# A change to a kernel

A Trainium2 kernel in Tile. Each change is traced through the code before it is run; then its result is given, and at the end why.

## The inputs

From the reference program:

~~~python
kernel_name = 'mk_conv_preact_d4_conv_nhwc16_321fe6'
~~~

The reference program's inputs, by name, type and shape:

~~~text
x: float32 [1024, 16, 16, 16]
L0_conv_core0: float32 [1, 16, 16, 16]
L0_conv_core1: float32 [16, 16, 16, 16]
L0_conv_core2: float32 [16, 16, 16, 1]
L1_conv_conv1_w: float32 [16, 1, 3, 3]
L1_conv_conv1_b: float32 [16]
L1_conv_conv2_w: float32 [16, 1, 3, 3]
L1_conv_conv2_b: float32 [16]
L1_conv_fc0_w: float32 [128, 48]
L1_conv_fc0_b: float32 [128]
L1_conv_fc1_w: float32 [16, 128]
L1_conv_fc1_b: float32 [16]
L2_conv_filters: float32 [3, 3, 16, 16]
L2_conv_bias: float32 [16]
L3_conv_conv1_w: float32 [16, 1, 3, 3]
L3_conv_conv1_b: float32 [16]
L3_conv_conv2_w: float32 [16, 1, 3, 3]
L3_conv_conv2_b: float32 [16]
L3_conv_fc0_w: float32 [128, 48]
L3_conv_fc0_b: float32 [128]
L3_conv_fc1_w: float32 [16, 128]
L3_conv_fc1_b: float32 [16]
~~~

## The kernel

This version passes the check below. Parts that the changes do not touch are left out, as marked.

~~~python
from collections import defaultdict
from contextlib import ExitStack
import concourse.bass as bass
import concourse.tile as tile
from concourse import mybir
from concourse._compat import with_exitstack
from concourse.masks import make_identity
F32 = mybir.dt.float32
BF16 = mybir.dt.bfloat16
AF = mybir.ActivationFunctionType
ALU = mybir.AluOpType
AX = mybir.AxisListType
ENG = mybir.EngineType
ORDERED = {ENG.PE, ENG.DVE, ENG.Activation, ENG.Pool}
PSUM = bass.MemoryType.PSUM
B, S, C = 1024, 16, 16
P = 128
NB = 512
NCH = B // NB
NL = 32
HID = 128
GN_EPS = 1e-5
ALIVE = 0.1
TERMS = [
# ... lines 25 to 34 left out
XPATS = [(0, 1), (2, None), (None, 0), (1, 2)]
# ... lines 36 to 45 left out
    tiles = defaultdict(lambda: [None, None])
# ... lines 47 to 50 left out
TRIPLES = [
# ... lines 52 to 56 left out
NSLOT = 24
def triple(wo):
    k, w = divmod(3 * wo, S)
    if w >= S - 2:
        n = 2 if w == S - 1 else 3
        return n, 12 + 3 * n
    return w % 2, 6 * k + 3 * (w % 2)
def channel(q, k, g):
    return 12 * q + 3 * ((k - g) % 4) + k
@with_exitstack
def conv_preact_kernel(ctx: ExitStack, tc: tile.TileContext, a: dict, out: bass.AP):
    nc = tc.nc
    V, A, G, T = nc.vector, nc.scalar, nc.gpsimd, nc.tensor
    ctx.enter_context(tc.manual_schedule(engines=ORDERED))
    const = ctx.enter_context(tc.tile_pool(name="const", bufs=1))
    big = ctx.enter_context(tc.tile_pool(name="big", bufs=1))
    dram = ctx.enter_context(tc.tile_pool(name="dram", bufs=1, space=bass.MemoryType.DRAM))
    XN = [big.tile([P, NL, NB], F32, tag=f"xn{i}", name=f"xn{i}") for i in range(2)]
    xf = [
        [dram.tile([8, 4, P, NB], F32, tag=f"xf{l}_{n}", name=f"xf{l}_{n}") for n in range(NCH)]
# ... lines 77 to 79 left out
    def stage(es, sb, ps):
        for key, sizes, kw in (("sb", sb, {}), ("ps", ps, {"space": PSUM})):
            p = es.enter_context(
                tc.tile_pool(name=f"{key}{len(pool)}", bufs=1, reuse_waits="tile", **kw)
            )
            pool[key] = p, sizes
        pool[len(pool)] = None
    def work(shape, tag, name, dt=F32):
        p, sizes = pool["sb"]
        return p.tile(shape, dt, tag=tag, name=name, bufs=sizes[tag])
    def bank(shape, tag, name):
        p, sizes = pool["ps"]
        return p.tile(shape, F32, tag=tag, name=name, bufs=sizes[tag])
    def psum(shape, name):
        return bank(shape, shared[0], name)
    flip, on_vector, shared = [0], [False], ["m"]
    def evac(dst, src):
        flip[0] ^= 1
        if flip[0] and not on_vector[0]:
            A.copy(dst, src)
        else:
            V.tensor_copy(dst, src)
    ident = const.tile([P, P], F32, tag="ident", name="ident")
    make_identity(nc, ident)
    def cst(name, shape, dt=F32):
        return const.tile(shape, dt, tag=name, name=name)
# ... lines 106 to 125 left out
        rows = slice(64 * hf, 64 * hf + 64)
# ... lines 127 to 160 left out
    def nca_weights(pre, room):
        L = {}
        fz = dram.tile([3, S + 2, HID], F32, tag=pre + "fz", name=pre + "fz")
        L["wy"] = wy = dram.tile([3, 4, 2, S, NSLOT, HID], F32, tag=pre + "wy", name=pre + "wy")
        L["pack"] = dram.tile([P, 833], F32, tag=pre + "pk", name=pre + "pk")
        flat = room.rearrange("p n b -> p (n b)")
        def tmp(rows, line, lo, n):
            return flat[0:rows, NB * line + lo : NB * line + lo + n]
        fc0n, fc1n = tmp(HID, 0, 0, 48), tmp(16, 0, 64, HID)
# ... lines 170 to 198 left out
        def dense0():
            pt = psum([16, 3, HID], pre + "pt")
            for s in range(3):
                T.transpose(pt[:, s], fc0n[:, 16 * s : 16 * s + 16], ident)
            evac(fc0t, pt.rearrange("p s k -> p (s k)"))
            nc.sync.dma_start(
                fz[:, 1 : S + 1].rearrange("s h k -> h s k"), fc0t.rearrange("p (s k) -> p s k", s=3)
            )
            nc.sync.dma_start(fz[:, 0], zero[0:3])
            nc.sync.dma_start(fz[:, S + 1], zero[0:3])
        def bias_lines():
            pf = psum([48, 3 * HID], pre + "pf")
            T.matmul(pf, ones, fc0t, start=True, stop=True)
            V.tensor_scalar(fcb, pf, cb, None, ALU.mult)
        def bias_rows():
            pb = psum([HID, 256], pre + "pb")
            for s in range(3):
                T.matmul(
                    pb, fcb[:, HID * s : HID * s + HID], ind[:, s], start=s == 0, stop=s == 2
                )
            V.tensor_scalar(pk[:, 512:768], pb, b0, None, ALU.add)
        def dense1():
            pt = psum([P, 16], pre + "pt1")
            T.transpose(pt, fc1n, ident[0:16, 0:16])
            V.memset(pk[:, 768:832], 0.0)
            for par in range(2):
                evac(pk[:, 768 + 48 * par : 784 + 48 * par], pt)
        def xpats():
            xw = pk[:, 0:512].rearrange("p (n k) -> p n k", n=4)
            V.memset(xw, 0.0)
            for n, pat in enumerate(XPATS):
                for v, s in enumerate(pat):
                    if s is not None:
                        nc.sync.dma_start(xw[16 * v : 16 * v + 16, n], fz[s, 1 : S + 1])
            for g in range(1, 4):
                nc.sync.dma_start(xw[32 * g : 32 * g + 32], xw[0:32])
            nc.sync.dma_start(L["pack"], pk)
# ... lines 236 to 252 left out
        def order():
# ... lines 254 to 263 left out
            for n, pats in enumerate(TRIPLES):
                for i, pat in enumerate(pats):
                    for v in range(2):
                        if pat[v] is None:
                            for s in slots(n, i):
                                nc.sync.dma_start(
                                    wy.rearrange("q g v h s k -> v s (q g) h k")[v, s],
                                    zero[0:12].unsqueeze(1).broadcast_to([12, S, HID]),
                                )
        def slots(n, i):
            return [6 * k + 3 * n + i for k in range(3)] if n < 2 else [12 + 3 * n + i]
        def fold(n):
            def go():
                for f in range(2):
                    uses = []
                    for m, pats in enumerate(TRIPLES):
                        for i, pat in enumerate(pats):
                            over = m == 2 and i > 0 or m == 3 and i > 1
                            if over == bool(f):
                                for v in range(2):
                                    if pat[v] == n:
                                        ks = range(3) if m < 2 else [m - 2]
                                        uses += zip(ks, slots(m, i), [v] * 3)
                    if not uses:
                        continue
                    e = fold_e[f]
                    for a2 in range(2):
                        pe = psum([P, NB], pre + "pe")
                        for hh in range(2):
                            h0 = NB * (2 * hh + a2)
                            T.matmul(
                                pe[64 * hh : 64 * hh + 36], tp[:, n, f], fs[:, h0 : h0 + NB],
                                start=True, stop=True,
                            )
                        for hh in range(2):
                            rows = slice(64 * hh, 64 * hh + 36)
                            evac(e[rows, NB * a2 : NB * a2 + NB], pe[rows])
                    for k, s, v in uses:
                        for hh in range(2):
                            r0 = 64 * hh + 12 * k
                            nc.sync.dma_start(
                                wy.rearrange("q g v h s k -> v s (q g) h k")[
                                    v, s, :, 8 * hh : 8 * hh + 8
                                ],
                                e[r0 : r0 + 12].rearrange("p (h k) -> p h k", h=8),
                            )
            return go
        steps = [inputs, 8, dense0, 4, bias_lines, 4, bias_rows, dense1, xpats, taps, 8, order, 4]
        return L, steps + [x for n in range(len(TERMS)) for x in (fold(n), 10)]
    conv = {}
    def conv_weights(room):
        fw = cst("fw", [P, 3, 4, C, 2])
        hw = cst("hw", [P, 3, C, 2])
        b2 = conv["b2"] = cst("b2", [P, 1])
        fn = room[:, 0:384].rearrange("p (y w o) -> p y w o", y=3, w=8)
        hn = cst("hn", [P, 3, C])
        V.memset(room[:, 0:384], 0.0)
        V.memset(hn, 0.0)
        V.memset(hw, 0.0)
        f = a["L2_conv_filters"]
        with nc.allow_non_contiguous_dma(reason="weights"):
            for w in range(8):
                for kw in range(3):
                    if 0 <= w + kw - 1 < 8:
                        wi = w + kw - 1
                        nc.sync.dma_start(
                            fn[32 * (wi // 2) + wi % 2 : 32 * (wi // 2) + 32 : 2, :, w],
                            f[:, kw].rearrange("y i o -> i y o"),
                        )
            nc.sync.dma_start(hn[0:32:2], f[:, 2].rearrange("y i o -> i y o"))
            nc.sync.dma_start(hn[97:128:2], f[:, 0].rearrange("y i o -> i y o"))
            for m in range(4):
                for v in range(2):
                    nc.sync.dma_start(
                        b2[32 * m + v : 32 * m + 32 : 2], a["L2_conv_bias"].unsqueeze(1)
                    )
        def spread():
            for y in range(3):
                V.tensor_copy(fw[:, y], fn[:, y].rearrange("p (w v) o -> p w o v", v=2))
            V.tensor_copy(hw[0:32, :, :, 1], hn[0:32])
            V.tensor_copy(hw[96:128, :, :, 0], hn[96:128])
        conv["fw"] = fw.rearrange("p y w o v -> p y (w o v)")
        conv["hw"] = hw.rearrange("p y o v -> p y (o v)")
        conv["spread"] = spread
    g_dram = dram.tile([S, 16, S, 256], F32, tag="g_dram", name="g_dram")
    w_dram = dram.tile([NL, 2, P, 16 * P], F32, tag="w_dram", name="w_dram")
    c_dram = dram.tile([16, 256], F32, tag="c_dram", name="c_dram")
    def train_setup(room):
        flat = room.rearrange("p n b -> p (n b)")
        c0 = flat[0:16, 14336:14592].rearrange("p (i o) -> p i o", o=S)
        c0n = flat[:, 0:32].rearrange("p (t k) -> p t k", t=2)
        c2 = flat[0:16, 512:768]
        c1n = flat[:, 1024:1536].rearrange("p (t f) -> p t f", t=2)
        nc.sync.dma_start(
            c1n,
            a["L0_conv_core1"].rearrange("k o i q -> (k o) (i q)").rearrange("(t p) f -> p t f", p=P),
        )
        nc.sync.dma_start(c2, a["L0_conv_core2"].rearrange("r o i k -> r (o i k)"))
        nc.sync.dma_start(
            c0n, a["L0_conv_core0"].rearrange("r o i k -> (r o i) k").rearrange("(t p) k -> p t k", p=P)
        )
        c1t = flat[0:16, 2048:6144].rearrange("p (t i m) -> p t i m", t=2, i=S)
        for t in range(2):
            for i2 in range(0, S, 4):
                pt = psum([16, 4, P], "pc1")
                for j in range(4):
                    T.transpose(pt[:, j], c1n[:, t, 16 * (i2 + j) : 16 * (i2 + j) + 16], ident)
                evac(c1t[:, t, i2 : i2 + 4], pt)
        for t in range(2):
            g = flat[:, 6144 + 4096 * t : 10240 + 4096 * t].rearrange("p (o j i) -> p o j i", o=S, j=S)
            for i2 in range(0, S, 2):
                pg = psum([P, 2, S, S], "pg")
                for j in range(2):
                    T.matmul(pg[:, j], c1t[:, t, i2 + j], c2, start=True, stop=True)
                evac(g[:, :, i2 : i2 + 2, :].rearrange("p o j i -> p j o i"), pg)
            nc.sync.dma_start(
                g_dram[:, 8 * t : 8 * t + 8].rearrange("o k q f -> (k q) o f"),
                g.rearrange("p o j i -> p o (j i)"),
            )
        pt = psum([16, 2, P], "pc0")
        for t in range(2):
            T.transpose(pt[:, t], c0n[:, t], ident)
        for t in range(2):
            evac(
                c0[:, :, 8 * t : 8 * t + 8].rearrange("p i o -> p o i"),
                pt[:, t].rearrange("p (o i) -> p o i", i=S),
            )
        nc.sync.dma_start(c_dram, c0.rearrange("p i o -> p (i o)"))
    def line_sum(parts, name, own):
        st = {}
        def first():
            if own:
                st["t"] = parts[0]()
                return add(parts[1])()
            st["t"] = work([P, 2, NB], "t4", name)
            V.tensor_tensor(st["t"], parts[0](), parts[1](), ALU.add)
        def add(p):
            return lambda: V.tensor_tensor(st["t"], st["t"], p(), ALU.add)
        def last():
            st["s"] = work([P, NB], "s", name + "s")
            V.tensor_tensor(st["s"], st["t"][:, 0], st["t"][:, 1], ALU.add)
        return st, [(1.2, first)] + [(1.2, add(p)) for p in parts[2:]] + [(0.8, last)]
    def squares(X, l0, n, on_act):
        def piece(l):
            def go():
                q = work([P, 2, NB], "t4", "sq")
                if on_act:
                    A.activation(q, X[:, l : l + 2], AF.Square)
                else:
                    V.tensor_tensor(q, X[:, l : l + 2], X[:, l : l + 2], ALU.mult)
                return q
            return go
        return [piece(l) for l in range(l0, l0 + n, 2)]
    def each(X, l0, n, m, op):
        def piece(l):
            def go():
                part = X[:, l : l + 2]
                V.tensor_tensor(part, part, m().unsqueeze(1).broadcast_to([P, 2, NB]), op)
            return (1.2, go)
        return [piece(l) for l in range(l0, l0 + n, 2)]
    def held(st):
        def copy():
            st["m"] = work([P, NB], "s", "m")
            A.copy(st["m"], st["p"])
        return [1, copy, 1]
    def rstd(st):
        def root():
            st["t"] = work([P, NB], "s", "t")
            A.activation(st["t"], st["ve"], AF.Sqrt)
        def newton():
            ve, t = st["ve"], st["t"]
            r = st["r"] = work([P, NB], "n", "r")
            V.reciprocal(r, t)
            V.tensor_tensor(t, r, r, ALU.mult)
            V.tensor_tensor(t, t, ve, ALU.mult)
            V.tensor_scalar(t, t, -0.5, 1.5, ALU.mult, ALU.add)
            V.tensor_tensor(r, r, t, ALU.mult)
        return [2, root, 3, (6, newton)]
    def norm_lines(X, gm, on_act=True):
        parts = [lambda l=l: X[:, l : l + 2] for l in range(0, NL, 2)]
        s1, steps = line_sum(parts, "s1", False)
        s2, more = line_sum(squares(X, 0, NL, on_act), "s2", True)
        st = {}
        def mean():
            st["p"] = psum([P, NB], "pmean")
            T.matmul(st["p"], gm, s1["s"], start=True, stop=True)
        def var():
            st["v"] = psum([P, NB], "pvar")
            T.matmul(st["v"], gm, s2["s"], start=True, stop=True)
        def keep():
            st["ve"] = work([P, NB], "n", "ve")
            V.tensor_scalar(st["ve"], st["v"], GN_EPS, None, ALU.add)
        steps = steps + [2, mean] + held(st) + each(X, 0, NL, lambda: st["m"], ALU.subtract)
        steps += more + [2, var, 1, keep] + rstd(st)
        return steps + each(X, 0, NL, lambda: st["r"], ALU.mult)
    def norm_cw(X, on_act):
        steps, st = [], {}
        for q in range(4):
            l0 = 8 * q
            parts = [lambda l=l: X[:, l : l + 2] for l in range(l0, l0 + 8, 2)]
            s1, more1 = line_sum(parts, "s1", False)
            s2, more2 = line_sum(squares(X, l0, 8, on_act), "s2", True)
            def mean(q=q, s1=s1):
                st["p"] = psum([P, NB], "pmean")
                T.matmul(st["p"], gm_cw, s1["s"], start=True, stop=True)
            def var(q=q, s2=s2):
                st["v"] = psum([P, NB], "pvar")
                rows = slice(32 * q, 32 * q + 32)
                T.matmul(
                    st["v"][rows], gv_cw.rearrange("p f j -> p (f j)"), s2["s"],
                    start=True, stop=True,
                )
            def keep(q=q):
                if q == 0:
                    st["ve"] = work([P, NB], "n", "ve")
                rows = slice(32 * q, 32 * q + 32)
                V.tensor_scalar(st["ve"][rows], st["v"][rows], GN_EPS, None, ALU.add)
            steps += more1 + [2, mean] + held(st) + each(X, l0, 8, lambda: st["m"], ALU.subtract)
            steps += more2 + [2, var, 1, keep]
        def spread(q):
            def go():
                st["p"] = psum([P, NB], "pr")
                rows = slice(32 * q, 32 * q + 32)
                T.matmul(st["p"], sel[rows], st["r"][rows], start=True, stop=True)
            return go
        steps += rstd(st) + [4]
        for q in range(4):
            steps += [spread(q)] + held(st) + each(X, 8 * q, 8, lambda: st["m"], ALU.mult)
        return steps
    def load_wc(X, src):
        return [
            lambda wh=wh, h=h: nc.sync.dma_start(X[:, 16 * wh + h : 16 * wh + h + 2], rows_wc(src, wh, h, 2))
            for wh in range(2)
            for h in range(0, S, 2)
        ]
    def load_cw(X, src):
        return [
            lambda q=q, w=w: nc.sync.dma_start(
                X[:, 8 * q + w : 8 * q + w + 2], src[w : w + 2, q].rearrange("w p b -> p w b")
            )
            for q in range(4)
            for w in range(0, 8, 2)
        ]
    def tile_cw(t, i):
        return t[i % 8, i // 8]
    def rows_wc(t, wh, h, n=1):
        t = t[4 * wh : 4 * wh + 4].rearrange("w q (c h) b -> (w q c) h b", h=S)
        return t[:, h : h + n]
    def rows_in(t, w):
        return t[w // 2].rearrange("q (c v h) b -> v (q c) h b", v=2, h=S)[w % 2]
    def input_steps(X, n):
        steps = []
        def load(h, xs):
            for bg in range(4):
                b0 = n * NB + bg * P
                x = work([P, 4, S, C], "xi", "xin")
                nc.sync.dma_start(
                    x.rearrange("p h w c -> p (h w c)"),
                    a["x"][b0 : b0 + P, h : h + 4].rearrange("b h w c -> b (h w c)"),
                )
                xs.append(x)
        def turn(h, j, wh, xs):
            pt = psum([P, 4, P], "ptin")
            for bg in range(4):
                T.transpose(
                    pt[:, bg], xs[bg][:, j, 8 * wh : 8 * wh + 8].rearrange("p w c -> p (w c)"), ident
                )
            evac(X[:, 16 * wh + h + j], pt.rearrange("p g b -> p (g b)"))
        for h in range(0, S, 4):
            xs = []
            steps += [lambda h=h, xs=xs: load(h, xs), 8]
            for j in range(4):
                for wh in range(2):
                    steps.append(lambda h=h, j=j, wh=wh, xs=xs: turn(h, j, wh, xs))
        for w in range(S):
            steps.append(
                lambda w=w: nc.sync.dma_start(
                    rows_in(xf[0][n], w),
                    X[16 * (w % 8) : 16 * (w % 8) + 16, 16 * (w // 8) : 16 * (w // 8) + 16],
                )
            )
        return steps
    def output_steps(n):
        steps = []
        def load(h, st):
            st["x"] = work([P, 2, NB], "xs", "xs")
            st["o"] = work([P, 4, 2, P], "xo", "xo")
            for w in range(S):
                nc.sync.dma_start(
                    st["x"][16 * (w % 8) : 16 * (w % 8) + 16, w // 8], rows_in(xf[4][n], w)[:, h]
                )
        def turn(bg, st):
            pt = psum([P, 2, P], "ptout")
            for wh in range(2):
                T.transpose(pt[:, wh], st["x"][:, wh, bg * P : bg * P + P], ident)
            evac(st["o"][:, bg], pt)
        def store(h, st):
            nc.sync.dma_start(
                out[n * NB : n * NB + NB, h].rearrange("(g b) w c -> b g (w c)", g=4),
                st["o"].rearrange("p g w c -> p g (w c)"),
            )
# ... lines 565 to 573 left out
    def layer_train(X, n):
        st = {}
        def gload(i):
            q, w2 = divmod(i, 8)
            g = st["g", i // 2] = work([P, 4, 256], "gq", "gq")
            for r in range(4):
                nc.sync.dma_start(
                    g[32 * r : 32 * r + 16], g_dram[4 * q + r, :, 2 * w2 : 2 * w2 + 4]
                )
        def wload(i, ih):
            w = st["w", i, ih] = work([P, S, 4, 2, S], "w", "w")
            if n > 0:
                nc.sync.dma_start(w.rearrange("p i c v o -> p (i c v o)"), w_dram[i, ih])
        def build(i, ih):
# ... lines 588 to 600 left out
            nc.sync.dma_start(w_dram[i, ih], w.rearrange("p i c v o -> p (i c v o)"))
        def fetch(i):
            st["r", i] = work([P, NB], "r", "res0")
            nc.sync.dma_start(st["r", i], tile_cw(xf[0][n], i))
        def prepare(i, k):
            if i >= NL:
                return
            if n > 0:
                if k in (0, 4):
                    wload(i, k // 4)
                return
            if k == 0 and i % 2 == 1 and i + 1 < NL:
                gload(i + 1)
            if k in (0, 4):
                build(i, k // 4)
        def start():
            if n == 0:
                st["c0"] = work([P, 256], "c0", "c0")
                for r in range(4):
                    nc.sync.dma_start(st["c0"][32 * r : 32 * r + 16], c_dram)
                gload(0)
            for k in range(8):
                prepare(0, k)
            fetch(0)
        def piece(i, k):
            def go():
                if k == 0:
                    st["po"] = bank([P, NB], "o", "po0")
                po = st["po"]
                for j in range(4 * k, 4 * k + 4):
                    ih, i1 = divmod(j, S)
                    T.matmul(
                        po, st["w", i, ih][:, i1].rearrange("p c v o -> p (c v o)"),
                        X[:, 16 * ih + i1], start=j == 0, stop=j == NL - 1,
                    )
                prepare(i + 1, k)
                if k == 0 and i + 1 < NL:
                    fetch(i + 1)
                if k == 7:
                    r = st["r", i]
                    V.tensor_tensor(r, r, po, ALU.add)
                    nc.sync.dma_start(tile_cw(xf[1][n], i), r)
            return go
        return start, [piece(i, k) for i in range(NL) for k in range(8)]
    def layer_conv(X, n):
        st = {}
        def start():
            fetch(0)
        def fetch(h):
            for wh in range(2):
                r = st["r", wh, h] = work([P, NB], "r", "res2")
                nc.sync.dma_start(r.unsqueeze(1), rows_wc(xf[2][n], wh, h))
        def pieces(h):
            ys = [y for y in range(3) if 0 <= h + y - 1 < S]
            def inner(y):
                for wh in range(2):
                    T.matmul(
                        st["po", h][wh], conv["fw"][:, y], X[:, 16 * wh + h + y - 1],
                        start=y == ys[0], stop=y == ys[-1],
                    )
            def first():
                if h + 1 < S:
                    fetch(h + 1)
                st["po", h] = [bank([P, NB], "o", "po2") for _ in range(2)]
                inner(ys[0])
            def across():
                for y in ys[1:-1]:
                    inner(y)
                for y in ys:
                    for wh in range(2):
                        rows, cols = (slice(0, 32), slice(96, 128))[:: 1 - 2 * wh]
                        T.matmul(
                            st["po", h][wh][cols], conv["hw"][rows, y],
                            X[rows, 16 * (1 - wh) + h + y - 1], start=False, stop=False,
                        )
                if h > 0:
                    finish(h - 1)
            def last():
                inner(ys[-1])
                if h == S - 1:
                    finish(h)
            return [first, across, last]
        def finish(h):
            for wh in range(2):
                r = st["r", wh, h]
                V.scalar_tensor_tensor(r, st["po", h][wh], conv["b2"], r, ALU.add, ALU.add)
                nc.sync.dma_start(rows_wc(xf[3][n], wh, h), r.unsqueeze(1))
        return start, [x for h in range(S) for x in pieces(h)]
    def layer_nca(X, n, l, L, xo=None):
        st = {}
        quads = [(q, w2, v) for q in range(4) for w2 in range(8) for v in range(2)]
        AHEAD, FAR = 2, 3
        BANKS, SKEW = 6, (0, 1, 2, 1)
        def rows_of(q, w2, v):
            return [16 * (4 * q + j) + 2 * w2 + v for j in range(4)]
        def weights(m):
            if m >= len(quads):
                return
            q, w2, v = quads[m]
            slot = triple(2 * w2 + v)[1]
            if q > 0:
                st["wq", m] = work([P, 3, HID], "wq", "wq")
                nc.sync.dma_start(
                    st["wq", m],
                    L["wy"][q - 1].rearrange("g v h s k -> (g v h) s k")[:, slot : slot + 3],
                )
        def lines(m):
            if m >= len(quads) or triple(2 * quads[m][1] + quads[m][2])[0] < 2:
                return
            nx = st["nx", m] = work([P, 2, NB], "nx", "nx")
            for r in rows_of(*quads[m]):
                tiles = row_tiles(r)
                g = tiles[0][0] % 4
                over = [t[0] % C for t in tiles if t[0] % 4 != g]
                c, n1 = over[0], len(over)
                nc.sync.dma_start(
                    nx[32 * g : 32 * g + 32, 0:n1],
                    X[32 * (c % 4) : 32 * (c % 4) + 32, 8 * (c // 4) : 8 * (c // 4) + n1],
                )
        def fetch(i):
            r = st["r", *divmod(i, 8)] = work([P, NB], "r", "res1")
            nc.sync.dma_start(r, tile_cw(xf[l][n], i))
        def start():
            st["m"] = work([P, 8, NB], "mask", "mask", BF16)
            for m in range(AHEAD):
                weights(m)
            for m in range(FAR):
                lines(m)
        def fc1(q, w2, v, hid):
            if v == 0:
                st["po"] = bank([P, NB], "o", "po1")
            po = st["po"]
            for j in range(4):
                T.matmul(
                    po[32 * j : 32 * j + 32], nca["w1"][:, v], hid[j], start=v == 0, stop=v == 1
                )
            if v == 1:
                finish(q, w2, po)
        def finish(q, w2, po):
            if q == 0:
                V.tensor_scalar(
                    st["f", w2][64:96], po[96:128], nca["b1"][96:128], ALIVE, ALU.add, ALU.is_gt
                )
            u = st["u", q, w2] = work([P, NB], "u", "u")
            V.scalar_tensor_tensor(u, po, nca["b1"], X[:, 8 * q + w2], ALU.add, ALU.add)
            if q > 0:
                residual(q, w2)
                return
            def masked():
                for w in range(w2 - 1 if w2 else 0, 8 if w2 == 7 else w2):
                    mask(w)
                    residual(0, w)
            after(2, masked)
        def flags(w2):
            f = st["f", w2] = work([P, NB], "f", "flags", BF16)
            V.tensor_scalar(f[96:128], X[96:128, w2], ALIVE, None, ALU.is_gt)
        def mask(w2):
            m = st["m"][:, w2]
            cnt = []
            for rg in (slice(96, 128), slice(64, 96)):
                pc = bank([P, NB], "h", "pcnt")
                ds = [d for d in range(3) if 0 <= w2 + d - 1 < 8]
                for d in ds:
                    T.matmul(
                        pc, alive_w[rg, d].rearrange("p c v h -> p (c v h)"),
                        st["f", w2 + d - 1][rg], start=d == ds[0], stop=d == ds[-1],
                    )
                cnt.append(pc)
            V.tensor_scalar(m, cnt[0], 0.5, None, ALU.is_gt)
            V.scalar_tensor_tensor(m, cnt[1], 0.5, m, ALU.is_gt, ALU.mult)
        def residual(q, w2):
            u, r = st["u", q, w2], st["r", q, w2]
            G.tensor_tensor(u, u, st["m"][:, w2], ALU.mult)
            G.tensor_tensor(r, r, u, ALU.add)
            if xo is None:
                nc.sync.dma_start(tile_cw(xf[l + 1][n], 8 * q + w2), r)
                return
            after(5, lambda: turn(q, w2, r))
        def turn(q, w2, r):
            pt = psum([P, 4, 4, 2, S], "ptx")
            for bg in range(4):
                T.transpose(
                    pt[:, bg].rearrange("p c v h -> p (c v h)"), r[:, bg * P : bg * P + P], ident
                )
            for v in range(2):
                evac(
                    xo[:, :, :, 2 * w2 + v, 4 * q : 4 * q + 4].rearrange("p g h c -> p g c h"),
                    pt[:, :, :, v],
                )
        later = []
        def after(n, fn):
            later.append((st["slot"] + n, fn))
        def plan():
            todo = [[] for _ in range(4)]
            for m, quad in enumerate(quads):
                for j, r in enumerate(rows_of(*quad)):
                    todo[row_tiles(r)[0][0] % 4].append((m, j, row_tiles(r)))
            left, ready = [4] * len(quads), [0.0] * len(quads)
            now, evacs, free_at, t, begun, f = [None] * 4, 0.0, [], 0, 0, 0
            while f < len(quads):
                if left[f] == 0 and ready[f] <= t:
                    yield f
                    f, t = f + 1, t + 1
# ... lines 804 to 806 left out
                for g in range(4):
                    if now[g] is None and todo[g] and begun >= SKEW[g] and todo[g][0][0] <= f + 2:
                        if len(free_at) + sum(x is not None for x in now) < BANKS:
                            now[g] = [*todo[g].pop(0), 0]
                    if now[g] is not None:
                        m, j, tiles, k = now[g]
                        out.append((m, j, k))
                        now[g][3] += 1
                        if k == len(tiles) - 1:
                            evacs = max(evacs, t + 1.15) + 0.75
                            free_at.append(evacs)
                            left[m], ready[m], now[g] = left[m] - 1, max(ready[m], evacs), None
                yield out
                t, begun = t + 1, begun + 1
        def step(slot):
            def go():
                t = st["slot"]
                if isinstance(slot, int):
                    q, w2, v = quads[slot]
                    fc1(q, w2, v, [st["hid", slot, j] for j in range(4)])
                else:
                    for x in slot:
                        tile_of_row(*x)
                due = [fn for n, fn in later if n <= t]
                later[:] = [x for x in later if x[0] > t]
                for fn in due:
                    fn()
                st["slot"] = t + 1
            return go
        def tile_of_row(m, j, k):
            q, w2, v = quads[m]
            r = rows_of(q, w2, v)[j]
            tiles = row_tiles(r)
            if k == 0:
                if st.setdefault("begun", -1) < m:
                    st["begun"] = m
                    weights(m + AHEAD)
                    lines(m + FAR)
                    if v == 0:
                        fetch(8 * q + w2)
                        if q == 0:
                            flags(w2)
                st["ph", m, j] = bank([P, NB], "h", "ph")
            ph = st["ph", m, j]
            ch, pair, pat = tiles[k]
            g = tiles[0][0] % 4
            rg = slice(32 * g, 32 * g + 32)
            if ch < C:
                w = nca["xw"][rg, XPATS.index(pat)]
            else:
                w = st["wq", m][rg, TRIPLES[triple(2 * w2 + v)[0]].index(pat)]
            x = X[rg, 8 * (ch % C // 4) + pair] if ch % 4 == g else st["nx", m][rg, pair]
            T.matmul(ph, w, x, start=k == 0, stop=k == len(tiles) - 1)
            if k == len(tiles) - 1:
                h = st["hid", m, j] = work([P, NB], "hid", "hid")
                A.activation(h, ph, AF.Relu, bias=nca["bt"][:, r : r + 1])
        def rest():
            while later:
                step([])()
        st["slot"] = 0
        return start, [step(slot) for slot in plan()] + [rest]
    def run(layer, loads=(), bg=(), lo=0.0, hi=1.0, by=0.0):
        start, main = layer
        start()
        loads, done = list(loads), 0
        bg = [b if isinstance(b, tuple) else (b, None) if not callable(b) else (1, b) for b in bg]
        total, spent, n = sum(b[0] for b in bg), 0.0, 0
        for i, step in enumerate(main):
            step()
            part = (i + 1) / len(main)
            while done < len(loads) and done < len(loads) * part / (by or 1e-9):
                loads[done]()
                done += 1
            part = (part - lo) / (hi - lo)
            while n < len(bg) and (spent < total * part or i == len(main) - 1):
                spent += bg[n][0]
                if bg[n][1] is not None:
                    bg[n][1]()
                n += 1
    def put(L):
        return lambda: nc.sync.dma_start(pack, L["pack"])
    X0, X1 = XN
    gn = dict(t4=3, s=2, n=2)
    with ExitStack() as es:
        stage(es, dict(gn, xi=12), dict(m=8))
        train_setup(X1)
        for step in input_steps(X0, 0) + norm_lines(X0, gm_in):
            step = step[1] if isinstance(step, tuple) else step
            if callable(step):
                step()
    L1, make1 = nca_weights("L1_conv_", X1[:, 0:16])
    L3, make3 = nca_weights("L3_conv_", X1[:, 16:32])
    with ExitStack() as es:
        stage(es, dict(gn, w=3, gq=2, r=2, xi=4, t4=2, c0=1), dict(o=2, w=4, m=2))
        run(
            layer_train(X0, 0),
            (),
            [lambda: conv_weights(X1[:, 8]), 20, lambda: conv["spread"]()] + make1 + make3
            + input_steps(X1, 1) + norm_lines(X1, gm_in),
        )
        run(layer_train(X1, 1), [put(L1)] + load_cw(X0, xf[1][0]), norm_cw(X0, True), 0.2, by=0.15)
    nca_sb = dict(t4=2, s=2, n=2, wq=5, mask=1, f=5, hid=8, u=2, r=3, nx=2)
    nca_ps = dict(h=6, o=2)
    conv_sb, conv_ps = dict(gn, r=6), dict(o=6, m=2)
    on_vector[0] = True
    with ExitStack() as es:
        shared[0] = "o"
        stage(es, nca_sb, nca_ps)
        run(layer_nca(X0, 0, 1, L1), load_cw(X1, xf[1][1]), norm_cw(X1, False), 0.2, by=0.3)
        run(
            layer_nca(X1, 1, 1, L1), load_wc(X0, xf[2][0]), norm_lines(X0, gm_wc, False), 0.2, by=0.3
        )
    with ExitStack() as es:
        shared[0] = "m"
        stage(es, conv_sb, conv_ps)
        run(layer_conv(X0, 0), load_wc(X1, xf[2][1]), norm_lines(X1, gm_wc), 0.15, 0.97, by=0.2)
        run(
            layer_conv(X1, 1), [put(L3)] + load_cw(X0, xf[3][0]), norm_cw(X0, True), 0.15, 0.97, by=0.2
        )
    with ExitStack() as es:
        shared[0] = "o"
        stage(es, nca_sb, nca_ps)
        run(layer_nca(X0, 0, 3, L3), load_cw(X1, xf[3][1]), norm_cw(X1, False), 0.2, by=0.3)
    with ExitStack() as es:
        stage(es, dict(nca_sb, xs=2, xo=2), nca_ps)
        xo = X0.rearrange("p n b -> p (n b)").rearrange("p (g h w c) -> p g h w c", g=4, h=S, w=S)
        run(layer_nca(X1, 1, 3, L3, xo), (), output_steps(0))
        for h in range(0, S, 8):
            for g in range(4):
# ... lines 936 to 940 left out
_INS = ["x", "L0_conv_core0", "L0_conv_core1", "L0_conv_core2"]
# ... lines 942 to 944 left out
def kernel(**inputs):
    import numpy as _np
    import concourse.bacc as _bacc
    from concourse.bass_utils import run_bass_kernel_spmd as _run
    nc = _bacc.Bacc("TRN2", target_bir_lowering=False, num_devices=1)
    arrays, args = {}, {}
    for name in _INS:
        v = _np.ascontiguousarray(inputs[name])
        arrays[f"in_{name}_dram"] = v
        args[name] = nc.dram_tensor(
            f"in_{name}_dram", v.shape, mybir.dt.from_np(v.dtype), kind="ExternalInput"
        ).ap()
    out = nc.dram_tensor("out_0_dram", (B, S, S, C), F32, kind="ExternalOutput").ap()
# ... lines 958 to 962 left out
~~~

## The check

Each version is built for the chip and then run in the instruction-level simulator with its race detector on. The run must end, and the outputs must be finite and agree with the reference within bounds. A version can fail by a data race, a semaphore race, a deadlock, NaN or inf, wrong values, a read of memory that it has not written, or a refusal by the build. The simulator fills memory that was never written with NaN and refuses most reads of bytes that still belong to an earlier tile. Tile gives a tile its slot at its first write; tiles of one tag take their slots in the order in which the code first writes them, while other ready work may be reordered; a deadlock over slots is found when the kernel is built.

## Change 1, to the kernel above

~~~diff
--- before.py
+++ after.py
@@ -310,15 +310,15 @@
             return go
         steps = [inputs, 8, dense0, 4, bias_lines, 4, bias_rows, dense1, xpats, taps, 8, order, 4]
         return L, steps + [x for n in range(len(TERMS)) for x in (fold(n), 10)]
-    conv = {}
+    conv_dram = dram.tile([P, 480], F32, tag="conv_dram", name="conv_dram")
+    b2 = cst("b2", [P, 1])
     def conv_weights(room):
-        fw = cst("fw", [P, 3, 4, C, 2])
-        hw = cst("hw", [P, 3, C, 2])
-        b2 = conv["b2"] = cst("b2", [P, 1])
-        fn = room[:, 0:384].rearrange("p (y w o) -> p y w o", y=3, w=8)
-        hn = cst("hn", [P, 3, C])
-        V.memset(room[:, 0:384], 0.0)
-        V.memset(hn, 0.0)
+        flat = room.rearrange("p n b -> p (n b)")
+        fn = flat[:, 0:384].rearrange("p (y w o) -> p y w o", y=3, w=8)
+        hn = flat[:, 384:432].rearrange("p (y o) -> p y o", y=3)
+        fw = flat[:, 512:896].rearrange("p (y w o v) -> p y w o v", y=3, w=4, v=2)
+        hw = flat[:, 896:992].rearrange("p (y o v) -> p y o v", y=3, v=2)
+        V.memset(flat[:, 0:432], 0.0)
         V.memset(hw, 0.0)
         f = a["L2_conv_filters"]
         with nc.allow_non_contiguous_dma(reason="weights"):
@@ -342,9 +342,8 @@
                 V.tensor_copy(fw[:, y], fn[:, y].rearrange("p (w v) o -> p w o v", v=2))
             V.tensor_copy(hw[0:32, :, :, 1], hn[0:32])
             V.tensor_copy(hw[96:128, :, :, 0], hn[96:128])
-        conv["fw"] = fw.rearrange("p y w o v -> p y (w o v)")
-        conv["hw"] = hw.rearrange("p y o v -> p y (o v)")
-        conv["spread"] = spread
+            nc.sync.dma_start(conv_dram, flat[:, 512:992])
+        return spread
     g_dram = dram.tile([S, 16, S, 256], F32, tag="g_dram", name="g_dram")
     w_dram = dram.tile([NL, 2, P, 16 * P], F32, tag="w_dram", name="w_dram")
     c_dram = dram.tile([16, 256], F32, tag="c_dram", name="c_dram")
@@ -389,7 +388,7 @@
                 pt[:, t].rearrange("p (o i) -> p o i", i=S),
             )
         nc.sync.dma_start(c_dram, c0.rearrange("p i o -> p (i o)"))
-    def line_sum(parts, name, own):
+    def line_sum(parts, name, own, dear=False):
         st = {}
         def first():
             if own:
@@ -402,7 +401,8 @@
         def last():
             st["s"] = work([P, NB], "s", name + "s")
             V.tensor_tensor(st["s"], st["t"][:, 0], st["t"][:, 1], ALU.add)
-        return st, [(1.2, first)] + [(1.2, add(p)) for p in parts[2:]] + [(0.8, last)]
+        x = 1.2 if dear else 0.0
+        return st, [(1.2 + 2 * x, first)] + [(1.2 + x, add(p)) for p in parts[2:]] + [(0.8, last)]
     def squares(X, l0, n, on_act):
         def piece(l):
             def go():
@@ -421,11 +421,17 @@
                 V.tensor_tensor(part, part, m().unsqueeze(1).broadcast_to([P, 2, NB]), op)
             return (1.2, go)
         return [piece(l) for l in range(l0, l0 + n, 2)]
-    def held(st):
+    def held(st, q=0):
         def copy():
-            st["m"] = work([P, NB], "s", "m")
-            A.copy(st["m"], st["p"])
-        return [1, copy, 1]
+            st["m", q] = work([P, NB], "s", "m")
+            A.copy(st["m", q], st["p"])
+        return (0, copy)
+    def woven(steps, *more):
+        out = []
+        for i, step in enumerate(steps):
+            out.append(step)
+            out += [(0, x) if callable(x) else x for n, x in more if n == i + 1]
+        return out
     def rstd(st):
         def root():
             st["t"] = work([P, NB], "s", "t")
@@ -442,7 +448,7 @@
     def norm_lines(X, gm, on_act=True):
         parts = [lambda l=l: X[:, l : l + 2] for l in range(0, NL, 2)]
         s1, steps = line_sum(parts, "s1", False)
-        s2, more = line_sum(squares(X, 0, NL, on_act), "s2", True)
+        s2, more = line_sum(squares(X, 0, NL, on_act), "s2", True, not on_act)
         st = {}
         def mean():
             st["p"] = psum([P, NB], "pmean")
@@ -453,42 +459,53 @@
         def keep():
             st["ve"] = work([P, NB], "n", "ve")
             V.tensor_scalar(st["ve"], st["v"], GN_EPS, None, ALU.add)
-        steps = steps + [2, mean] + held(st) + each(X, 0, NL, lambda: st["m"], ALU.subtract)
-        steps += more + [2, var, 1, keep] + rstd(st)
+        steps = steps + [5, mean, 2, held(st), 2] + each(X, 0, NL, lambda: st["m", 0], ALU.subtract)
+        steps += more + [5, var, 2, keep] + rstd(st)
         return steps + each(X, 0, NL, lambda: st["r"], ALU.mult)
     def norm_cw(X, on_act):
-        steps, st = [], {}
+        st = {}
+        sums, sq, mean, var, keep, spread = [], [], [], [], [], []
         for q in range(4):
             l0 = 8 * q
             parts = [lambda l=l: X[:, l : l + 2] for l in range(l0, l0 + 8, 2)]
             s1, more1 = line_sum(parts, "s1", False)
-            s2, more2 = line_sum(squares(X, l0, 8, on_act), "s2", True)
-            def mean(q=q, s1=s1):
+            s2, more2 = line_sum(squares(X, l0, 8, on_act), "s2", True, not on_act)
+            sums.append(more1)
+            sq.append(each(X, l0, 8, lambda q=q: st["m", q], ALU.subtract) + more2)
+            rows = slice(32 * q, 32 * q + 32)
+            def mean_q(s1=s1):
                 st["p"] = psum([P, NB], "pmean")
                 T.matmul(st["p"], gm_cw, s1["s"], start=True, stop=True)
-            def var(q=q, s2=s2):
+            def var_q(rows=rows, s2=s2):
                 st["v"] = psum([P, NB], "pvar")
-                rows = slice(32 * q, 32 * q + 32)
                 T.matmul(
                     st["v"][rows], gv_cw.rearrange("p f j -> p (f j)"), s2["s"],
                     start=True, stop=True,
                 )
-            def keep(q=q):
-                if q == 0:
+            def keep_q(rows=rows):
+                if rows.start == 0:
                     st["ve"] = work([P, NB], "n", "ve")
-                rows = slice(32 * q, 32 * q + 32)
                 V.tensor_scalar(st["ve"][rows], st["v"][rows], GN_EPS, None, ALU.add)
-            steps += more1 + [2, mean] + held(st) + each(X, l0, 8, lambda: st["m"], ALU.subtract)
-            steps += more2 + [2, var, 1, keep]
-        def spread(q):
-            def go():
+            def spread_q(rows=rows):
                 st["p"] = psum([P, NB], "pr")
-                rows = slice(32 * q, 32 * q + 32)
                 T.matmul(st["p"], sel[rows], st["r"][rows], start=True, stop=True)
-            return go
-        steps += rstd(st) + [4]
+            mean.append(mean_q)
+            var.append(var_q)
+            keep.append(keep_q)
+            spread.append(spread_q)
+        steps = sums[0] + woven(sums[1], (2, mean[0]), (3, held(st, 0))) + [1] + sq[0]
+        for q in (1, 2):
+            steps += woven(
+                sums[q + 1], (2, var[q - 1]), (3, mean[q]), (4, keep[q - 1]), (4, held(st, q))
+            ) + [2] + sq[q][:4]
+            if q == 1:
+                steps += sq[q][4:]
+        steps += woven(sq[2][4:], (2, mean[3]), (3, held(st, 3)))
+        steps += woven(sq[3], (2, var[2]), (4, keep[2])) + [5, var[3], 2, keep[3]]
+        steps += rstd(st) + [4, spread[0], 2, held(st, 0), 2]
         for q in range(4):
-            steps += [spread(q)] + held(st) + each(X, 8 * q, 8, lambda: st["m"], ALU.mult)
+            mul = each(X, 8 * q, 8, lambda q=q: st["m", q], ALU.mult)
+            steps += woven(mul, (2, spread[q + 1]), (3, held(st, q + 1))) if q < 3 else mul
         return steps
     def load_wc(X, src):
         return [
@@ -642,9 +659,15 @@
                     nc.sync.dma_start(tile_cw(xf[1][n], i), r)
             return go
         return start, [piece(i, k) for i in range(NL) for k in range(8)]
+    conv = {}
     def layer_conv(X, n):
         st = {}
         def start():
+            if n == 0:
+                conv["w"] = w = work([P, 480], "cv", "convw")
+                nc.sync.dma_start(w, conv_dram)
+                conv["fw"] = w[:, 0:384].rearrange("p (y m) -> p y m", y=3)
+                conv["hw"] = w[:, 384:480].rearrange("p (y m) -> p y m", y=3)
             fetch(0)
         def fetch(h):
             for wh in range(2):
@@ -661,6 +684,8 @@
             def first():
                 if h + 1 < S:
                     fetch(h + 1)
+                if h > 1:
+                    store(h - 2)
                 st["po", h] = [bank([P, NB], "o", "po2") for _ in range(2)]
                 inner(ys[0])
             def across():
@@ -679,12 +704,16 @@
                 inner(ys[-1])
                 if h == S - 1:
                     finish(h)
+                    store(h - 1)
+                    store(h)
             return [first, across, last]
         def finish(h):
             for wh in range(2):
                 r = st["r", wh, h]
-                V.scalar_tensor_tensor(r, st["po", h][wh], conv["b2"], r, ALU.add, ALU.add)
-                nc.sync.dma_start(rows_wc(xf[3][n], wh, h), r.unsqueeze(1))
+                V.scalar_tensor_tensor(r, st["po", h][wh], b2, r, ALU.add, ALU.add)
+        def store(h):
+            for wh in range(2):
+                nc.sync.dma_start(rows_wc(xf[3][n], wh, h), st["r", wh, h].unsqueeze(1))
         return start, [x for h in range(S) for x in pieces(h)]
     def layer_nca(X, n, l, L, xo=None):
         st = {}
@@ -729,6 +758,8 @@
         def fc1(q, w2, v, hid):
             if v == 0:
                 st["po"] = bank([P, NB], "o", "po1")
+                if q > 0:
+                    fetch(8 * q + w2)
             po = st["po"]
             for j in range(4):
                 T.matmul(
@@ -746,11 +777,14 @@
             if q > 0:
                 residual(q, w2)
                 return
+            ws = range(w2 - 1 if w2 else 0, 8 if w2 == 7 else w2)
             def masked():
-                for w in range(w2 - 1 if w2 else 0, 8 if w2 == 7 else w2):
+                for w in ws:
                     mask(w)
                     residual(0, w)
-            after(2, masked)
+            for w in ws:
+                fetch(w)
+            after(3, masked)
         def flags(w2):
             f = st["f", w2] = work([P, NB], "f", "flags", BF16)
             V.tensor_scalar(f[96:128], X[96:128, w2], ALIVE, None, ALU.is_gt)
@@ -773,9 +807,9 @@
             G.tensor_tensor(u, u, st["m"][:, w2], ALU.mult)
             G.tensor_tensor(r, r, u, ALU.add)
             if xo is None:
-                nc.sync.dma_start(tile_cw(xf[l + 1][n], 8 * q + w2), r)
-                return
-            after(5, lambda: turn(q, w2, r))
+                after(7, lambda: nc.sync.dma_start(tile_cw(xf[l + 1][n], 8 * q + w2), r))
+            else:
+                after(8, lambda: turn(q, w2, r))
         def turn(q, w2, r):
             pt = psum([P, 4, 4, 2, S], "ptx")
             for bg in range(4):
@@ -842,10 +876,8 @@
                     st["begun"] = m
                     weights(m + AHEAD)
                     lines(m + FAR)
-                    if v == 0:
-                        fetch(8 * q + w2)
-                        if q == 0:
-                            flags(w2)
+                    if v == 0 and q == 0:
+                        flags(w2)
                 st["ph", m, j] = bank([P, NB], "h", "ph")
             ph = st["ph", m, j]
             ch, pair, pat = tiles[k]
@@ -886,7 +918,7 @@
     def put(L):
         return lambda: nc.sync.dma_start(pack, L["pack"])
     X0, X1 = XN
-    gn = dict(t4=3, s=2, n=2)
+    gn = dict(t4=3, s=3, n=2)
     with ExitStack() as es:
         stage(es, dict(gn, xi=12), dict(m=8))
         train_setup(X1)
@@ -894,6 +926,7 @@
             step = step[1] if isinstance(step, tuple) else step
             if callable(step):
                 step()
+    ctx.enter_context(tc.manual_schedule(engines={ENG.SP}))
     L1, make1 = nca_weights("L1_conv_", X1[:, 0:16])
     L3, make3 = nca_weights("L3_conv_", X1[:, 16:32])
     with ExitStack() as es:
@@ -901,13 +934,13 @@
         run(
             layer_train(X0, 0),
             (),
-            [lambda: conv_weights(X1[:, 8]), 20, lambda: conv["spread"]()] + make1 + make3
+            [lambda: conv.update(s=conv_weights(X1[:, 8:10])), 20, lambda: conv["s"]()] + make1 + make3
             + input_steps(X1, 1) + norm_lines(X1, gm_in),
         )
         run(layer_train(X1, 1), [put(L1)] + load_cw(X0, xf[1][0]), norm_cw(X0, True), 0.2, by=0.15)
-    nca_sb = dict(t4=2, s=2, n=2, wq=5, mask=1, f=5, hid=8, u=2, r=3, nx=2)
+    nca_sb = dict(t4=2, s=3, n=2, wq=5, mask=1, f=5, hid=8, u=2, r=3, nx=2)
     nca_ps = dict(h=6, o=2)
-    conv_sb, conv_ps = dict(gn, r=6), dict(o=6, m=2)
+    conv_sb, conv_ps = dict(gn, s=3, r=8, cv=1), dict(o=6, m=2)
     on_vector[0] = True
     with ExitStack() as es:
         shared[0] = "o"
~~~

### Trace

1. Diff, in order.
   - `conv_weights` builds `fn`, `hn`, `fw`, `hw` in `X1[:, 8:10]`. `spread` stores 480 columns to the new `conv_dram`, and `b2` becomes a top-level constant.
   - `line_sum` gets `dear` (cost only). `held` keys `m` by q and costs 0. `woven` is new, `norm_lines` changes its pauses, and `norm_cw` is reordered over tags `s`, `n` and the shared PSUM tag.
   - `layer_conv` loads `w` (tag `cv`) at n == 0; stores move to `store(h)`.
   - `layer_nca` moves `fetch` to `fc1`/`finish`, delays `masked` to 3, the store to 7 and `turn` to 8.
   - `manual_schedule(engines={ENG.SP})` is entered after the first stage. Slots: `s=3`, conv `r=8`, `cv=1`.

2. Conv staging. `flat` has 1024 columns. `V.memset(flat[:, 0:432], 0.0)` covers `fn` (0:384) and `hn` (384:432). `fw` is 512:896, filled by three copies of 128 columns. `hw` is 896:992, 96 columns, cleared and then partly copied over. The store reads 512:992, exactly the 480 columns written. `make1` may reuse those lines of X1, but it runs later in the background list and Tile orders overlapping accesses. The reader `w` is filled at `layer_conv(X0, 0)`, after `spread`. Column order: (w o v) is 4·16·2 = 128, and `(y m)` over 384 gives m = 128; `hw` gives m = 32. Both match the old views.

3. Life of `w`. It is written at n == 0 and read again by `layer_conv(X1, 1)`. Both runs are inside the same `stage`, and `cv` is allocated once, so nothing replaces it.

4. Conv `r`: are eight slots enough with SP in order? At `first` of h = 5, `fetch(6)` is issued, then `store(3)`. Live before the fetch: h = 3, 4, 5, two each, six. The fetch makes eight. At h = 2, `fetch(3)` joins 0, 1, 2: eight. At h = 15 there is no fetch; `store(13)` runs, then `finish(15)`, `store(14)`, `store(15)`. Each fetch's freed slot was stored earlier on SP. For the second run, `fetch(0)` follows all stores. With six slots this would cycle; with eight it does not. `finish(h-1)` in `across(h)` precedes `store(h-1)` in `first(h+1)`, so the data is ready.

5. Space, per partition, in the final stage: `big` is 2·32·512·4 = 131072. The stage has wq 7680, mask 8192, f 5120, hid 16384, u 4096, r 6144, nx 8192, xs 8192, xo 8192, in all 72192. The total is 203264 plus constants. The earlier version had 203264 plus constants as well. Constants lose `fw` 1536, `hw` 384 and `hn` 192, or 2112; in the stages with a norm `s` adds 2048. Outside the conv stage, which also adds `r` and `cv` but is far smaller, the net change there is −64 bytes, so the peak does not grow.

6. `norm_cw`, tag `s` with three slots. First writes: s1_0, m0, s1_1, s2_0 (s1_0 read by mean0), s1_2 (m0 used by the subtracts), m1 (s1_1 read by mean1), s2_1 (var0 done), s1_3, m2, m3 (var1 done), s2_2 (mean3 done), s2_3, t, then the four m of the multiply pass. Every reuse follows its last reader in code. `st["p"]` is copied by `held` before the next mean, and `keep_q` reads `st["v"]` before the next `var_q`. `ve` rows 0:32 to 96:128 are all written before `root`. Quarter 0's `m0` is copied before `sq[0]`; m1 and m2 likewise.

7. Shared PSUM tag in the NCA stages: `shared[0] = "o"`, `o=2`. The weave is `(2, var[q-1]), (3, mean[q]), (4, keep[q-1])`, so var and mean banks overlap, and `po` may be open. Can three be wanted? If `po` is open at mean, mean waits for var's bank, which `keep` frees on VectorE. Between them in code stands one `last` of cost 0.8. With 64 quads at about 3.3 to 4 steps, N is near 245. The background total is near 128 over 0.8·N, about 0.65 per step, so mean and keep are 1 or 2 steps apart. A cycle needs the v == 1 `fc1`, whose `finish` is on VectorE, inside that gap: then keep waits behind `finish`, `finish` behind a matmul queued after mean, and mean for keep. Pairs are about 8 steps apart, and there are two such places in each of the two `norm_cw` runs. The exact steps depend on `plan` and `row_tiles`, partly left out. This stays possible, not shown.

8. The other case: `po` first written between mean and keep. It waits for keep, and its own `finish` comes about four steps later, behind keep. No cycle.

9. NCA `r=3` with SP in order. In q = 0, `finish(w2)` fetches w2−1; `masked` runs 3 steps on, its store 7 more. At w2 = 6 (step T) row 5 is fetched and stored at T+10. At w2 = 7 rows 6 and 7 are fetched. Quad 16 then fetches row 8, the fourth tile, which needs row 5's slot. Quads 14, 15, 16 take about two or three tile steps each plus three `fc1` steps, so quad 16 falls near T+10. `go` runs `fc1` before `due`, so the step must exceed T+10. Six banks and 0.75 per evacuation stretch the spacing beyond 3. This too rests on the left-out part of `plan`. Row 9 comes at quad 18, needing row 6's store at quad 15 plus 10; three quads of about 4 steps give 12, which clears.

10. In q > 0 a fetch comes every 8 steps or so, `finish` 4 later, the store 7 after that, about 11 from fetch. Two tiles are live, so three slots hold. For `xo` the turn is at 8, giving 12, also fine. Tag `u`, two slots: in q = 0 u(w2) is consumed 3 steps after `finish(w2+1)`, ahead of `finish(w2+2)`. Flags: f[w−1] is last read by mask(w), before `flags(w+4)` at quad 2w+8. `rest` drains `later`, including stores appended by residuals.

11. SP order for the other loads: wq with five slots loads m+2 when m begins, and the holder m−3 has been used because `todo[0][0] <= f + 2`. nx: two holders per 16 quads, so reuse is long after use. Input loads wait only on transposes earlier in code. DMA completion is still waited on by Tile's semaphores, so SP order adds no unordered access.

12. Weighing. Data, coverage, slots of `s`, conv `r` and space all close. The only live danger is a build-time cycle, at PSUM `o` in step 7 or at `r` in step 9, both matters of a step or two of margin. The printed lines establish neither. The riskiest new access is row 8's fetch into row 5's slot; the line that should close it is `after(7, ...)`, with the bank-limited spacing of quads. The forecast is a pass, with deadlock as the main alternative.

Verdict before the run: it passes the check (chance of passing: 60 in 100).

### Result

The version deadlocked.

~~~text
DeadlockException: Deadlock detected!
Tile res1_6171 (needed by I-6172, InstDMACopy from kernel.py::751) is waiting for a slot of tag 'r' of pool 'sb4' (bufs=3); all of that tag's slots are held by res1_6072, res1_6146, res1_6148.
If the tiles on a line above must be live at the same time, raise bufs= for their tag or give some of them another tag.
  line 991, in kernel: with tile.TileContext(nc) as tc:
~~~

## Trying a fix

Step 9 found it: in 'sb4' (bufs=3) res1_6171 is likely row 8, and res1_6072, res1_6146, res1_6148 rows 5, 6, 7. Row 5's store follows the fetch on SP. The release must come first in code; step 7's PSUM pair has the same form.

~~~diff
--- before.py
+++ after.py
@@ -497,5 +497,5 @@
         for q in (1, 2):
             steps += woven(
-                sums[q + 1], (2, var[q - 1]), (3, mean[q]), (4, keep[q - 1]), (4, held(st, q))
+                sums[q + 1], (2, var[q - 1]), (3, keep[q - 1]), (3, mean[q]), (4, held(st, q))
             ) + [2] + sq[q][:4]
             if q == 1:
@@ -747,5 +747,9 @@
                     X[32 * (c % 4) : 32 * (c % 4) + 32, 8 * (c // 4) : 8 * (c // 4) + n1],
                 )
+        ends = []
         def fetch(i):
+            if st.setdefault("live", 0) == pool["sb"][1]["r"] and ends:
+                ends[0]()
+            st["live"] += 1
             r = st["r", *divmod(i, 8)] = work([P, NB], "r", "res1")
             nc.sync.dma_start(r, tile_cw(xf[l][n], i))
@@ -807,8 +811,15 @@
             G.tensor_tensor(u, u, st["m"][:, w2], ALU.mult)
             G.tensor_tensor(r, r, u, ALU.add)
-            if xo is None:
-                after(7, lambda: nc.sync.dma_start(tile_cw(xf[l + 1][n], 8 * q + w2), r))
-            else:
-                after(8, lambda: turn(q, w2, r))
+            def end():
+                if end not in ends:
+                    return
+                ends.remove(end)
+                st["live"] -= 1
+                if xo is None:
+                    nc.sync.dma_start(tile_cw(xf[l + 1][n], 8 * q + w2), r)
+                else:
+                    turn(q, w2, r)
+            ends.append(end)
+            after(7 if xo is None else 8, end)
         def turn(q, w2, r):
             pt = psum([P, 4, 4, 2, S], "ptx")
~~~

A fetch that finds three live rows first issues the oldest finished row's store, or its `turn` in the last run, so the release precedes the waiter; other delays stay. No space is added. `keep` before `mean` removes the third PSUM bank wanted in step 7. The residual of row 5 must precede quad 16, which the three-step delay makes likely. An unrelated fault hidden behind the first remains the main risk. Chance of passing: 80 in 100.

The patched version passed the check.

The run confirms that the release before a waiting fetch removes the deadlock for the check; the patched version was not run on a chip. The patch cures the fault and keeps SP pinned. It gives up part of the delay of the store, or of `turn` in the last run, only where a fetch finds three live rows and one of them has had its residual. If none has, the guard issues nothing, and the fetch still stands before its release. The `keep` swap was not tested alone, and the spacing of quads rests on left-out lines of `plan`.

## Why change 1 failed

The deciding rule is that a queue held to code order cannot reach a release that stands behind the instruction waiting for it, so where the release of a slot is a store on SP, that store has to come earlier in the code than the fetch on SP that needs the slot. It comes from the code and the message. The kernel before the change also had `r=3`, but it stored inside `residual` at once and did not pin SP.

On a chip. The build stops while the instructions are being ordered, so no program exists and nothing reaches a chip.

The trace in hindsight. Step 9 found the place and left it open: "so quad 16 falls near T+10". Its own count, three quads of two or three tile steps plus three `fc1` steps, gives T+9 to T+12, while T+11 is needed. It then leaned on evacuation that stretches "the spacing beyond 3" without counting: four rows at 0.75 are 3 steps a quad, which supports no more than about T+9. `todo[0][0] <= f + 2` also lets tiles run ahead, so `fc1` steps can follow sooner.

The same step took about 4 steps a quad to close row 9 ("give 12, which clears"), though 3 a quad gives 9 against the same 10. Step 12 then named `after(7, ...)` with "the bank-limited spacing of quads" as what should close the access, though neither closes it, and forecast a pass over two open slot cycles.

Step 7's PSUM cycle stays undecided by these runs: the failing run reported tag `r`, and the patched version puts `keep` before `mean`, so its pass does not test the old order.

To carry over. When a change delays stores and pins the DMA queue to code order, count at each fetch, and above all at a boundary between loop phases (here the double fetch at `w2` = 7 followed by quad 16) how many tiles of the tag are fetched before the oldest store is issued. A margin that the lowest spacing does not cover is open, not closed.
